# A change to a kernel

A Trainium2 kernel in raw Bass. Each change is traced through the code before it is run; then its result is given, and at the end why.

## The inputs

The reference program's inputs, by name, type and shape:

~~~text
x: float32 [16, 64, 512]
ctx_4096: float32 [16, 64, 512]
pos_BxS2: int32 [16, 64]
mask_BxSxS2_ik0: int32 [16, 64, 64]
L0_attn_w_attn: float32 [512, 1536]
L0_attn_b_attn: float32 [1536]
L0_attn_w_proj: float32 [512, 512]
L0_attn_b_proj: float32 [512]
L0_xattn_Wq: float32 [512, 4096]
L0_xattn_Wk: float32 [512, 1024]
L0_xattn_Wv: float32 [512, 1024]
L0_xattn_Wo: float32 [4096, 512]
L0_ffn_base_W: float32 [512, 512]
L0_ffn_router_W: float32 [8, 512]
L0_ffn_lora_A: float32 [8, 512, 16]
L0_ffn_lora_B: float32 [8, 16, 512]
L1_attn_wq: float32 [4096, 512]
L1_attn_wk: float32 [1024, 512]
L1_attn_wv: float32 [1024, 512]
L1_attn_wo: float32 [512, 4096]
L1_xattn_Wq: float32 [512, 512]
L1_xattn_bq: float32 [512]
L1_xattn_Wk: float32 [512, 512]
L1_xattn_bk: float32 [512]
L1_ffn_gate_q: int32 [1376, 512]
L1_ffn_gate_scale: float32 [1376]
L1_ffn_gate_A: float32 [512, 32]
L1_ffn_gate_B: float32 [32, 1376]
L1_ffn_up_q: int32 [1376, 512]
L1_ffn_up_scale: float32 [1376]
L1_ffn_up_A: float32 [512, 32]
L1_ffn_up_B: float32 [32, 1376]
L1_ffn_down_q: int32 [512, 1376]
L1_ffn_down_scale: float32 [512]
L1_ffn_down_A: float32 [1376, 32]
L1_ffn_down_B: float32 [32, 512]
~~~

## The kernel

This version passes the check below. Parts that the changes do not touch are left out, as marked.

~~~python
import math
from contextlib import ExitStack
import concourse.bass as bass
import numpy as np
from concourse import mybir
F32 = mybir.dt.float32
F32R = mybir.dt.float32r
I32 = mybir.dt.int32
U32 = mybir.dt.uint32
ALU = mybir.AluOpType
ACT = mybir.ActivationFunctionType
AXX = mybir.AxisListType.X
P = 128
B, S, D = 16, 64, 512
TOK = B * S
NT = TOK // P
KC = D // P
HALF = TOK // 2
NH, HD = 32, 128
KVH = 8
GROUP = NH // KVH
NPAIR = KVH // 2
A_HD = D // NH
WINDOW = S + TOK + S
EXPERTS, RANK = 8, 16
INNER, LR_RANK = 1376, 32
NI = -(-INNER // P)
# ... lines 28 to 33 left out
def f32(ap):
    return ap.bitcast(F32)
def build_program(nc, io):
    ctx = ExitStack()
    def sb(stack, name, shape, dt=F32):
        return stack.enter_context(nc.sbuf_tensor("sb_" + name, shape, dt))
    def sem(name):
        return ctx.enter_context(nc.semaphore(name))
# ... lines 42 to 46 left out
    bankA = [ctx.enter_context(nc.psum_tensor(f"bankA{i}", [P, 512], F32)) for i in range(2)]
    bankT = [ctx.enter_context(nc.psum_tensor(f"bankT{i}", [P, 512], F32)) for i in range(2)]
    bankY = [ctx.enter_context(nc.psum_tensor(f"bankY{i}", [P, 512], F32)) for i in range(2)]
    bankO = ctx.enter_context(nc.psum_tensor("bankO", [P, 2, 512], F32))
# ... lines 51 to 59 left out
    def product(out, pairs, start=True, stop=True):
# ... lines 61 to 63 left out
    def three(lhs, rhs):
        return [(lhs[0], rhs[0]), (lhs[0], rhs[1]), (lhs[1], rhs[0])]
    def window(kt, b, *lead):
        at = S + b * S - (S if b % 2 == 0 else 0)
# ... lines 68 to 77 left out
    def ln_roots(act, n, g):
        first, end = LN_GROUPS[g]
        act.wait_ge(ln_mean, n * NT + end)
        nc.scalar.activation(rstd[:, first:end], moments[:, first:end, 1], ACT.Sqrt, bias=epsilon[:]).then_inc(ln_sqrt, 1)
# ... lines 82 to 110 left out
    def ln_low_parts(dve, n, tiles=range(NT)):
# ... lines 112 to 115 left out
    def ln_high_parts(act, n, tiles=range(NT)):
# ... lines 117 to 120 left out
    def ln_tensor(pe, n, tiles=range(4, NT)):
        for t in tiles:
# ... lines 123 to 125 left out
            for k in range(KC):
                done = nc.tensor.transpose(ln_banks[t][:, k * P:(k + 1) * P], xtok[:, t, k * P:(k + 1) * P], ident[:])
# ... lines 128 to 155 left out
    y_ready = sem("A_yready"); y_done = sem("A_ydone")
    with ExitStack() as mem:
# ... lines 158 to 161 left out
        V = sb(mem, "AV", [P, KC, B, P])
# ... lines 163 to 175 left out
        pt = [sb(mem, f"Apt{i}", [P, D]) for i in range(2)]
# ... lines 177 to 199 left out
        with nc.Block() as block:
# ... lines 201 to 232 left out
            def _(pool):
# ... lines 234 to 236 left out
                for n, x in enumerate(order):
# ... lines 238 to 250 left out
                    nc.gpsimd.tensor_tensor(dst[1], at, f32(dst[0]), ALU.subtract).then_inc(w_low, 1)
# ... lines 252 to 265 left out
            def _(pe):
                for k in range(KC):
                    pe.wait_ge(in_low, k + 1)
                    for i in range(4):
                        if k == 0 and i < 2:
                            pe.wait_ge(w_low, order.index(("qk", i)) + 1)
                        done = product(kqbank[i], three([w[:, i % 2, k, :] for w in wqk], [w[:, k, i // 2 * HALF:(i // 2 + 1) * HALF] for w in xT]), start=k == 0, stop=k == KC - 1)
                        if k == KC - 1:
                            done.then_inc(a_ready, 1)
                def values(t):
                    if t >= 2:
                        v_drained(pe, t - 2)
                    for k in range(KC):
                        if t == 0:
                            pe.wait_ge(w_low, order.index(("v", k)) + 1)
                        done = product(bankT[t % 2][:], three([w[:, k, t * P:(t + 1) * P] for w in xT], [w[:, k, :] for w in wbig]), start=k == 0, stop=k == KC - 1)
                    done.then_inc(a_ready, 1)
                def project(c, i, chunks):
# ... lines 284 to 292 left out
                    done = product(bankY[a][:], [x for k in chunks for x in three([w[:, a, k, :] for w in wqk], [w[:, k, cols] for w in xT])],
                                   start=0 in chunks, stop=KC - 1 in chunks)
                    if KC - 1 in chunks:
                        done.then_inc(a_ready, 1)
                def scores(n):
# ... lines 298 to 303 left out
                    for a in range(2):
                        done = nc.tensor.matmul(bankA[n % 2][:, a * 256:(a + 1) * 256], qz[h][:, pr, 2 * a:2 * a + 2, :].rearrange("p f s -> p (f s)"),
                                                kd[h][:, 2 * pr + a].rearrange("p j k -> p (j k)"), start=True, stop=True)
                    done.then_inc(s_ready, 1)
                def attend(n):
                    c, bp_ = n // NT, n % NT
                    if n == 0:
                        pe.wait_ge(v_zero, 2)
                        v_drained(pe, 3)
                        v_drained(pe, NT - 1)
                        pe.wait_ge(k_moved, 6)
                        pe.wait_ge(q_done, 6)
                    if n >= LAST_CHUNK + 2:
                        pe.wait_ge(o_low, n - 1 - LAST_CHUNK)
                    elif n >= 2:
                        pe.wait_ge(o_done, n - 1)
                    pe.wait_ge(pt_done, n + 1)
                    for a in range(2):
                        for e in range(2):
                            for jj in range(2):
                                b, m = 2 * bp_ + e, jj + (0 if a == e else 2)
                                at = (2 * a + jj) * P + e * S
                                done = nc.tensor.matmul(bankO[32 * m:32 * m + 32, n % 2, e * S:(e + 1) * S], V[:, c, b, 32 * m:32 * m + 32],
                                                        pt[n % 2][:, at:at + S], start=True, stop=True)
                    done.then_inc(o_ready, 1)
# ... lines 329 to 337 left out
                def output_last(t):
                    pe.wait_ge(o_low, t + 1)
                    product(bankY[t % 2][:], three([w[:, KC - 1, :] for w in oS[t % 2]], [w[:, KC - 1, :] for w in wbig]), start=False).then_inc(y_ready, 1)
# ... lines 341 to 345 left out
                for n in range(UNITS):
                    pe.wait_ge(st["prob"], n + 1)
                    if n >= 2:
                        pe.wait_ge(pt_done, n - 1)
                    else:
                        v_drained(pe, NT - 2 + n)
                    for i in range(4):
                        done = nc.tensor.transpose(bankT[n % 2][:, i * P:(i + 1) * P], sc[n % 3][:, 2 * i:2 * i + 2, :].rearrange("p j k -> p (j k)"), ident[:])
                    done.then_inc(t_ready, 1)
# ... lines 355 to 366 left out
            def _(act):
                for k in range(KC):
                    act.wait_ge(in_xT[k], 16)
                    nc.scalar.activation(xT[0][:, k, :], rawx[:, k, :], ACT.Copy).then_inc(in_high, 1)
                def values(t):
                    act.wait_ge(a_ready, 4 + t + 1)
                    for e in range(2):
                        for j, rows in enumerate((LOW, HIGH)):
                            nc.scalar.activation(V[rows, :, 2 * t + e, :].rearrange("p c (m j d) -> p c m j d", j=2, d=A_HD)[:, :, :, j, :],
                                                 bankT[t % 2][e * S:(e + 1) * S].rearrange("p (c m j d) -> p c m j d", c=KC, j=2, d=A_HD)[:, :, :, j, :],
                                                 ACT.Copy).then_inc(v_late, 1)
                def keys(c, h):
# ... lines 379 to 388 left out
                    for j in range(4):
                        nc.scalar.activation(kd[h][:, :, j, :], kt[:].rearrange("p r e s -> p (r e) s"), ACT.Copy, scale=own[:, j:j + 1]).then_inc(k_done, 1)
# ... lines 391 to 402 left out
                def move(n):
                    c, t = n // NT, n % NT
                    act.wait_ge(o_ready, n + 1)
                    src = bankO[:, n % 2, 0:P]
                    if n < LAST_CHUNK:
                        nc.scalar.activation(V[:, c - 1, t, :] if c else first_o[:, t, :], src, ACT.Identity, bias=bv[:, c:c + 1]).then_inc(o_done, 1)
                    else:
                        if t >= 2:
                            act.wait_ge(y_ready, t - 1)
                        nc.scalar.activation(oS[t % 2][0][:, c, :], src, ACT.Identity, bias=bv[:, c:c + 1]).then_inc(o_high, 1)
                def split_early(t):
                    if t >= 2:
                        act.wait_ge(y_ready, t - 1)
                    act.wait_ge(o_done, LAST_CHUNK - NT + t + 1)
                    nc.scalar.activation(oS[t % 2][0][:, 0, :], first_o[:, t, :], ACT.Copy).then_inc(e_high, 1)
                    nc.scalar.activation(oS[t % 2][0][:, 1:KC - 1, :], V[:, 0:KC - 2, t, :], ACT.Copy).then_inc(e_high, 1)
# ... lines 419 to 429 left out
                for n in range(UNITS):
                    act.wait_ge(t_ready, n + 1)
                    if n >= 2:
                        act.wait_ge(o_ready, n - 1)
                    nc.scalar.activation(pt[n % 2][:], bankT[n % 2][:], ACT.Copy).then_inc(pt_done, 1)
                    if n:
                        move(n - 1)
                    if n == UNITS - 2:
                        ln_roots(act, 0, 0)
# ... lines 439 to 448 left out
            def _(dve):
                nc.vector.memset(v_blocks(LOW, 1), 0.0).then_inc(v_zero, 1)
                for k in range(KC):
                    dve.wait_ge(in_high, k + 1)
                    nc.vector.tensor_tensor(xT[1][:, k, :], rawx[:, k, :], f32(xT[0][:, k, :]), ALU.subtract).then_inc(in_low, 1)
                def values(t):
                    dve.wait_ge(a_ready, 4 + t + 1)
                    for e in range(2):
                        for j, rows in enumerate((LOW, HIGH)):
                            nc.vector.tensor_copy(V[rows, :, 2 * t + e, :].rearrange("p c (m j d) -> p c m j d", j=2, d=A_HD)[:, :, :, j, :],
                                                  bankT[t % 2][e * S:(e + 1) * S].rearrange("p (c m j d) -> p c m j d", c=KC, j=2, d=A_HD)[:, :, :, j, :]).then_inc(v_early, 1)
                def front(n):
# ... lines 461 to 470 left out
                    nc.vector.tensor_tensor(s3, s3, mx[:, n % 2, :].unsqueeze(2).to_broadcast([P, HEADS, S]), ALU.subtract).then_inc(st["sub"], 1)
# ... lines 472 to 481 left out
                def low_early(t):
                    dve.wait_ge(e_high, 2 * (t + 1))
                    if t >= 2:
                        dve.wait_ge(y_ready, t - 1)
                    nc.vector.tensor_tensor(oS[t % 2][1][:, 0, :], first_o[:, t, :], f32(oS[t % 2][0][:, 0, :]), ALU.subtract).then_inc(e_low, 1)
                    nc.vector.tensor_tensor(oS[t % 2][1][:, 1:KC - 1, :], V[:, 0:KC - 2, t, :], f32(oS[t % 2][0][:, 1:KC - 1, :]), ALU.subtract).then_inc(e_low, 1)
                def low_last(t):
                    dve.wait_ge(o_high, t + 1)
                    nc.vector.scalar_tensor_tensor(oS[t % 2][1][:, KC - 1, :], bankO[:, t % 2, 0:P], bv[:, KC - 1:KC], f32(oS[t % 2][0][:, KC - 1, :]),
                                                   ALU.add, ALU.subtract).then_inc(o_low, 1)
                    dve.wait_ge(o_low, t + 1)
                def residual(t):
                    dve.wait_ge(y_ready, t + 1)
                    dve.wait_ge(pbias, t + 1)
                    nc.vector.tensor_tensor(xtok[:, t, :], xtok[:, t, :], bankY[t % 2][:], ALU.add).then_inc(y_done, 1)
                    dve.wait_ge(y_done, t + 1)
                    ln_follow(dve, 0, t)
# ... lines 499 to 507 left out
                for n in range(UNITS):
# ... lines 509 to 513 left out
                    if LAST_CHUNK < n < UNITS - 1:
                        residual(n - LAST_CHUNK - 1)
                low_last(NT - 1)
                residual(NT - 2)
                residual(NT - 1)
    SLOTS = 2 * NT
    KEYS_AT = SLOTS - 3
    VALUES_AT = {10: 4, 12: 5, 14: 6, 15: 7}
    def slot_banks(u, final):
        banks = []
        if u + 2 < SLOTS or not final:
            banks.append(("S", u + 2))
        if u in VALUES_AT and not final:
            banks.append(("V", VALUES_AT[u]))
        if u + 6 < SLOTS or not final:
            banks.append(("Q", u + 6))
        if u == KEYS_AT and not final:
            banks += [("K", n) for n in range(4, 8)]
        return banks
    def late(u):
        return u % 4 == 2
    START = [("V", n) for n in range(4)] + [("K", n) for n in range(4)] + [("Q", n) for n in range(4)] + [("Q", 4), ("S", 0), ("S", 1), ("Q", 5)]
    TURN = [x for u in range(SLOTS) for x in slot_banks(u, False)]
    LAST = [x for u in range(SLOTS) for x in slot_banks(u, True)]
# ... lines 538 to 543 left out
    class Part:
        def __init__(self, it, order, blocks):
            started = order is not START
            self.it, self.order, self.blocks, self.final = it, order, blocks, order is LAST
            self.banks, self.qks, self.weights = it * TURN_BANKS, it * TURN_QK, it * len(TURN_BLOCKS)
# ... lines 549 to 560 left out
        def unit(self, u):
            return self.it * SLOTS + u
    assert not any(len(x) % 2 for x in (START, TURN, LAST, START_BLOCKS, TURN_BLOCKS, LAST_BLOCKS))
    group_names = ("w_high", "w_low", "padded", "a_ready", "swapped", "roped", "turned", "qk_done", "v_done",
                   "t_ready", "pt_done", "o_ready", "o_high", "o_low", "wo_used", "y_ready", "y_done")
    group_sems = [raw_of["G"], softmax_stages("G")] + [sem("G_" + name) for name in group_names]
    tabled = sem("G_tabled"); flipped = sem("G_flipped"); bounded = sem("G_bounded"); in_bound = sem("G_inbound")
    def grouped_attention(tag, norm, first, source, rope, following):
        w_raw, st, w_high, w_low, padded, a_ready, swapped, roped, turned, qk_done, v_done, \
            t_ready, pt_done, o_ready, o_high, o_low, wo_used, y_ready, y_done = group_sems
        final = first + NPAIR - 1
        with ExitStack() as mem:
            with ExitStack() as early:
                sb(early, f"{tag}rows", [P, NT, 2 * P])
                mask = sb(early, f"{tag}mask", [P, NT, P], I32); hidden = sb(early, f"{tag}hidden", [P, NT, P])
            qT = sb(mem, f"{tag}qT", [P, B, GROUP, S])
            wk = [sb(mem, f"{tag}wk{i}", [P, 2, KC, HD], F32R) for i in range(2)]
            wv = [sb(mem, f"{tag}wv{i}", [P, KC, 2 * HD], F32R) for i in range(2)]
            wq = [sb(mem, f"{tag}wq{i}", [P, GROUP, KC, HD], F32R) for i in range(2)]
            wo = [sb(mem, f"{tag}wo{i}", [P, GROUP, D], F32R) for i in range(2)]
            kt = sb(mem, f"{tag}kt", [P, 2, WINDOW])
            V = sb(mem, f"{tag}V", [P, NT, 2 * HD])
            sc = [sb(mem, f"{tag}sc{i}", [P, 2, 2, S]) for i in range(4)]
            pt = [sb(mem, f"{tag}pt{i}", [P, GROUP * S]) for i in range(2)]
            oT = [[sb(mem, f"{tag}oT{i}{p}", [P, GROUP, 2, S], F32R) for p in range(2)] for i in range(2)]
            mx = sb(mem, f"{tag}mx", [P, 2, 4]); sm = sb(mem, f"{tag}sm", [P, 2, 4]); ri = sb(mem, f"{tag}ri", [P, 2, 4])
            if rope:
                sw = [sb(mem, f"{tag}sw{i}", [P, HALF]) for i in range(2)]
                table = sb(mem, f"{tag}table", [P, 2, TOK]); bound = sb(mem, f"{tag}bound", [P, NT, P])
            else:
                bound = sb(mem, f"{tag}bound", [P, P])
            bound_of = lambda u: bound[:, u % NT, :] if rope else bound[:]
            def halves(pair, pattern):
                flat = [w[:].rearrange(pattern) for w in pair]
                return [[f[:, i * BLK:(i + 1) * BLK] for f in flat] for i in range(2)]
            dst = {"k": [w[:].rearrange("p h k n -> p (h k n)") for w in wk], "v": [w[:].rearrange("p k n -> p (k n)") for w in wv]}
# ... lines 597 to 602 stand in the diff
                    turn(Part(it, TURN, TURN_BLOCKS))
                turn(Part(final, LAST, LAST_BLOCKS))
            with nc.Block() as block:
                @block.sync
                def _(sp):
                    if rope:
                        sp.dma_start(mask[:], io["mask"]).then_inc(in_bound, 16)
                    else:
                        sp.dma_start(bound[:], io["causal"]).then_inc(in_bound, 16)
                    def load(part):
                        for n in range(len(part.blocks)):
                            at = part.weights + n
                            if part.order is START and n < NRAW:
# ... lines 616 to 622 left out
                def _(pool):
                    part = Part(first, START, START_BLOCKS)
                    for n, name in enumerate(START_BLOCKS):
# ... lines 626 to 628 left out
                        nc.gpsimd.tensor_tensor(dst[name][1], raw[n % 2][:], f32(dst[name][0]), ALU.subtract).then_inc(w_low, 1)
# ... lines 630 to 632 left out
                def _(pe):
                    if first == 0:
                        pe.sem_inc(wo_used, 1)
                    ln_tensor(pe, norm)
                    def flip(*tiles):
                        for t in tiles:
                            if t >= 2:
                                pe.wait_ge(tabled, t - 1)
                            for i in range(2):
                                done = nc.tensor.transpose(bankO[:, t % 2, i * P:(i + 1) * P], table_rows[:, t, i * P:(i + 1) * P], ident[:])
                            done.then_inc(flipped, 1)
                    def wait_drained(part, x):
                        kind, n = x
                        if kind == "S":
                            pe.wait_ge(st["masked"], part.unit(n) + 1)
                        elif kind == "V":
                            pe.wait_ge(v_done, part.it * 4 + n + 1)
                        else:
                            pe.wait_ge(roped if rope else qk_done, part.qk(x) + 1)
                    def take(part, x):
# ... lines 653 to 655 left out
                        elif part.order is not START:
                            wait_drained(part, ("Q", 5) if at else ("S", 1))
                            if at == 0:
                                wait_drained(part, ("V", 3))
                        return bankA[part.buffer(x)]
                    def project(part, x):
                        bank, (kind, n) = take(part, x), x
                        if part.order is START and not (rope and kind in "KV"):
                            tiles = {"V": max(2 * n + 2, 4), "K": NT // 2 * (n % 2 + 1), "Q": NT // 2 * (n // 4 + 1), "S": NT // 2}[kind]
                            pe.wait_ge(ln_low, norm * NT + tiles)
                        if kind == "K":
# ... lines 667 to 670 left out
                            cols = slice(n % 2 * HALF, (n % 2 + 1) * HALF)
                            done = product(bank[:], [x for k in range(KC) for x in three([w[:, n // 2 % 2, k, :] for w in wk], [s[:, k, cols] for s in source])])
                        elif kind == "Q":
                            if n % 8 in (0, 2):
                                pe.wait_ge(w_low, part.block({0: "q0", 2: "q1", 8: "q0", 10: "q1", 16: "q2", 18: "q3"}[n]))
                            cols = slice(n // 4 % 2 * HALF, (n // 4 % 2 + 1) * HALF)
                            done = product(bank[:], [x for k in range(KC) for x in three([w[:, n % 4, k, :] for w in wq], [s[:, k, cols] for s in xT])])
                        elif kind == "V":
                            if n % 4 == 0:
                                pe.wait_ge(w_low, part.block("v"))
                            for t in (n % 4 * 2, n % 4 * 2 + 1):
                                done = product(bank[:, t % 2 * 256:t % 2 * 256 + 256],
                                               [x for k in range(KC) for x in three([s[:, k, t * P:(t + 1) * P] for s in source], [w[:, k, :] for w in wv])])
                        else:
                            t, j = n % NT, n // NT % 2
                            if n % 4 == 0:
                                needed = ("K", 7) if n == SLOTS else ("Q", n // NT * 8 + (3 if t == 0 else 7))
                                pe.wait_ge(qk_done, part.qk(needed) + 1)
                            for hp in range(2):
                                for b in range(2):
                                    at = (hp * 2 + b) * P
                                    done = nc.tensor.matmul(bank[:, at:at + P], qT[:, 2 * t + b, 2 * hp:2 * hp + 2, :].rearrange("p h q -> p (h q)"),
                                                            window(kt, 2 * t + b, slice(None), j), start=True, stop=True)
                        done.then_inc(a_ready, 1)
                    def output(part, u):
                        if u % NT == 0:
                            pe.wait_ge(w_low, part.block("o3" if u else "o1"))
                        pe.wait_ge(o_low, part.unit(u) + 2)
                        pe.wait_ge(y_done, part.unit(u) + 1)
                        pairs = [x for h in range(GROUP) for x in three([o[:, h].rearrange("p b q -> p (b q)") for o in oT[u % 2]], [w[:, h, :] for w in wo])]
                        if u % NT == NT - 1:
                            product(bankY[u % 2][:], pairs[:len(pairs) // 2], stop=False).then_inc(wo_used, 1)
# ... lines 703 to 708 stand in the diff
                        for x in START:
                            if rope and x == ("V", 0):
                                pe.wait_ge(ln_low, norm * NT + 4)
                            if rope and x[0] == "V":
                                flip(2 * x[1], 2 * x[1] + 1)
                            project(part, x)
                    def turn(part):
                        for u in range(SLOTS):
                            banks = slot_banks(u, part.final)
                            pe.wait_ge(st["prob"], part.unit(u) + 1)
                            pe.wait_ge(pt_done, part.unit(u) + 1)
                            for hp in range(2):
                                done = nc.tensor.transpose(bankT[u % 2][:, hp * P:(hp + 1) * P], sc[u % 4][:, hp].rearrange("p b k -> p (b k)"), ident[:])
# ... lines 722 to 743 stand in the diff
                def projected(u, final):
                    return [("Q", u + 5)] * (u % NT > 0 and (u + 5 < SLOTS or not final)) + [("K", n) for n in range(4, 8) if u == KEYS_AT + 1 and not final]
                def projected_last(u, final):
                    return [("Q", u + 6)] * (u % NT == NT - 1 and (u + 6 < SLOTS or not final))
                def half_of(x):
                    kind, n = x
                    h = n % 2 if kind == "K" else n // 4 % 2
                    if kind == "K":
                        return kt[:, n // 2 % 2, S + h * HALF:S + h * HALF + HALF].rearrange("p (b s) -> p b s", s=S), h
                    return qT[:, h * B // 2:(h + 1) * B // 2, n % 4, :], h
                @block.scalar
                def _(act):
                    ln_high_parts(act, norm)
                    if first == 0:
                        act.sem_inc(pt_done, 2)
                    def queries_or_keys(part, x):
                        act.wait_ge(a_ready, part.bank(x) + 1)
                        if rope:
                            if part.order is not START or only_qk(START).index(x) >= 2:
                                act.wait_ge(qk_done, part.qk(x) - 1)
                            for i in range(2):
                                nc.scalar.activation(sw[part.swap(x)][64 * i:64 * i + 64, :], bankA[part.buffer(x)][64 - 64 * i:P - 64 * i, :], ACT.Copy).then_inc(swapped, 1)
                        else:
                            nc.scalar.activation(half_of(x)[0], bankA[part.buffer(x)][:].rearrange("p (b s) -> p b s", s=S), ACT.Copy).then_inc(qk_done, 1)
                    def values(part, n):
                        act.wait_ge(a_ready, part.bank(("V", n)) + 1)
                        i = n % 4 * 2
                        nc.scalar.activation(V[:, i:i + 2, :].rearrange("p t n -> p (t n)"), bankA[part.buffer(("V", n))][:], ACT.Copy).then_inc(v_done, 1)
                    def exp(part, u):
                        act.wait_ge(st["sub"], part.unit(u) + 1)
                        flat = sc[u % 4][:].rearrange("p a b k -> p (a b k)")
                        nc.scalar.activation(flat, flat, ACT.Exp, scale=HD ** -0.5).then_inc(st["exp"], 1)
                    def weights_high(part, name):
# ... lines 777 to 779 left out
                        if name in ("o0", "o2"):
                            act.wait_ge(wo_used, part.it * 2 + (1 if name == "o0" else 2))
                        elif name in ("o1", "o3"):
                            act.wait_ge(y_done, part.it * SLOTS + (2 if name == "o1" else NT + 2))
# ... lines 784 to 787 left out
                        nc.scalar.activation(dst[name][0], raw[n % 2][:], ACT.Copy).then_inc(w_high, 1)
                    def start(part):
                        for x in START:
                            if x[0] == "V":
                                values(part, x[1])
                            elif x[0] == "S":
# ... lines 794 to 798 left out
                    def turn(part):
                        for u in range(SLOTS):
                            banks = projected(u, part.final)
                            if len(banks) > 1:
                                for x in banks:
                                    queries_or_keys(part, x)
                            if u % NT == 0:
                                weights_high(part, "o2" if u else "o0")
                            act.wait_ge(t_ready, part.unit(u) + 1)
                            nc.scalar.activation(pt[u % 2][:], bankT[u % 2][:, 0:GROUP * S], ACT.Copy).then_inc(pt_done, 1)
                            if u % NT == 0:
                                weights_high(part, "o3" if u else "o1")
                            if late(u - 1) and (u + 1 < SLOTS or not part.final):
# ... lines 812 to 830 stand in the diff
                @block.vector
                def _(dve):
                    ln_low_parts(dve, norm)
                    if first == 0:
                        dve.sem_inc(o_low, 1)
                        dve.sem_inc(y_done, 2)
                    dve.wait_ge(in_bound, 16 * (first // NPAIR + 1))
                    if rope:
                        def to_table(*tiles):
                            for t in tiles:
                                dve.wait_ge(flipped, t + 1)
                                nc.vector.tensor_copy(table[:, :, t * P:(t + 1) * P], bankO[:, t % 2, 0:2 * P].rearrange("p (a c) -> p a c", a=2)).then_inc(tabled, 1)
                        to_table(0, 1)
                        nc.vector.tensor_scalar(hidden[:], mask[:], 0, -1.0e9 * HD ** 0.5, ALU.is_equal, ALU.mult).then_inc(bounded, 1)
# ... lines 845 to 852 left out
                    def rotate(part, *banks):
                        for x in banks:
                            to, h = half_of(x)
                            half, b = slice(h * HALF, (h + 1) * HALF), sw[part.swap(x)]
# ... lines 857 to 865 left out
                    def front(part, u):
# ... lines 867 to 869 left out
                        nc.vector.tensor_tensor(s3, bankA[part.buffer(("S", u))][:].rearrange("p (a c) -> p a c", a=2)[:, :, S:S + P],
                                                bound_of(u).unsqueeze(1).to_broadcast([P, 2, P]), ALU.min).then_inc(st["masked"], 1)
                        yield
                        dve.wait_ge(st["masked"], part.unit(u) + 1)
                        nc.vector.tensor_reduce(mx[:, u % 2, :], s4, AXX, ALU.max).then_inc(st["max"], 1)
                        yield
                        dve.wait_ge(st["max"], part.unit(u) + 1)
                        nc.vector.tensor_tensor(s4, s4, mx[:, u % 2, :].unsqueeze(2).to_broadcast([P, 4, S]), ALU.subtract).then_inc(st["sub"], 1)
                    def back(part, u):
                        s4 = sc[u % 4][:].rearrange("p a b k -> p (a b) k")
                        dve.wait_ge(st["exp"], part.unit(u) + 1)
                        nc.vector.tensor_reduce(sm[:, u % 2, :], s4, AXX, ALU.add).then_inc(st["sum"], 1)
                        yield
                        dve.wait_ge(st["sum"], part.unit(u) + 1)
                        nc.vector.reciprocal(ri[:, u % 2, :], sm[:, u % 2, :]).then_inc(st["inv"], 1)
                        yield
                        dve.wait_ge(st["inv"], part.unit(u) + 1)
                        nc.vector.tensor_tensor(s4, s4, ri[:, u % 2, :].unsqueeze(2).to_broadcast([P, 4, S]), ALU.mult).then_inc(st["prob"], 1)
                    def residual(part, u):
                        t = u % NT
                        dve.wait_ge(y_ready, part.unit(u) + 1)
                        nc.vector.tensor_tensor(xtok[:, t, :], xtok[:, t, :], bankY[u % 2][:], ALU.add).then_inc(y_done, 1)
                        if part.final and u >= NT:
                            dve.wait_ge(y_done, part.unit(u) + 3)
                            ln_follow(dve, norm + 1, t)
                    def weights_low(part, name):
# ... lines 896 to 899 left out
                        nc.vector.tensor_tensor(dst[name][1], raw[n % 2][:], f32(dst[name][0]), ALU.subtract).then_inc(w_low, 1)
                    def start(part):
                        if rope:
                            in_turns(rotate(part, *only_qk(START)[:8]))
                        in_turns(rotate(part, ("Q", 4)) if rope else None, front(part, 0))
                        in_turns(front(part, 1), back(part, 0))
                        if rope:
                            in_turns(rotate(part, ("Q", 5)))
                    def turn(part):
                        for u in range(SLOTS):
                            banks = projected(u, part.final)
                            scores = front(part, u + 2) if u + 2 < SLOTS or not part.final else None
                            if u % NT == 0:
                                weights_low(part, "o2" if u else "o0")
# ... lines 914 to 924 stand in the diff
                                weights_low(part, SPLIT_AT[u])
# ... lines 926 to 931 stand in the diff
                                residual(part, u)
                    run(dve, start, turn)
    grouped_attention("B", 0, 0, cT, True, (raw_of["C"], [(raw[0][:], io["war"]), (raw[1][:], io["wb"][:, 0:BLK])]))
    def block_loader(sp, blocks, raw, w_raw, w_low):
        for n, (src, rows, cols, *_) in enumerate(blocks):
            if n >= NRAW:
                sp.wait_ge(w_low, n - NRAW + 1)
                sp.dma_start(raw[n % NRAW][0:rows, 0:cols], src).then_inc(w_raw[n % NRAW], 16)
    def split_block(pool, n, rows, cols, dst, raw, w_raw, w_high, w_low):
        src = raw[n % NRAW][0:rows, 0:cols]
        pool.wait_ge(w_raw[n % NRAW], 16 * (n // NRAW + 1))
        high_part(dst[0], src).then_inc(w_high, 1)
        pool.wait_ge(w_high, n + 1)
        nc.gpsimd.tensor_tensor(dst[1], src, f32(dst[0]), ALU.subtract).then_inc(w_low, 1)
    w_raw = raw_of["C"]; w_high = sem("C_whigh"); w_low = sem("C_wlow")
    small = sem("C_small"); a_ready = sem("C_aready"); a_done = sem("C_adone"); route = sem("C_route"); route_exp = sem("C_rexp")
    t_ready = sem("C_tready"); m_high = sem("C_mhigh"); m_low = sem("C_mlow"); y_ready = sem("C_yready"); y_done = sem("C_ydone")
    ER = EXPERTS * RANK
    with ExitStack() as mem:
# ... lines 951 to 954 left out
        earlier = sb(mem, "Cearlier", [P, EXPERTS, EXPERTS])
# ... lines 956 to 958 left out
        ybank = [bankY[0][:], bankY[1][:], bankO[:, 0, :], bankO[:, 1, :]]
# ... lines 960 to 963 left out
        with nc.Block() as block:
# ... lines 965 to 970 left out
            def _(pool):
                for n, (_, rows, cols, dst) in enumerate(blocks):
                    split_block(pool, n, rows, cols, dst, raw, w_raw, w_high, w_low)
            @block.tensor
            def _(pe):
                tok = lambda t: slice(t * P, (t + 1) * P)
                ln_tensor(pe, 1)
                pe.wait_ge(w_low, 1)
                for t in range(NT):
# ... lines 980 to 982 left out
                    product(bankA[t % 2][:, 0:256], [x for k in range(KC) for x in three([s[:, k, tok(t)] for s in xT], [w[:, k, :] for w in war])]).then_inc(a_ready, 1)
                def dense(t):
                    if t >= 4:
                        pe.wait_ge(y_done, t - 3)
                    product(ybank[t % 4], [x for k in range(KC) for x in three([s[:, k, tok(t)] for s in xT], [w[:, k, :] for w in wb])], stop=False)
                def experts(t):
                    product(ybank[t % 4], three([m[:, tok(t)] for m in mT], [w[:] for w in wup]), start=False).then_inc(y_ready, 1)
# ... lines 990 to 994 left out
                for t in range(NT):
                    done = nc.tensor.transpose(bankT[t // 4][:, t % 4 * P:(t % 4 + 1) * P], mid[:, t, :], ident[:])
                    if t % 4 == 3:
                        done.then_inc(t_ready, 1)
# ... lines 999 to 1010 left out
            def _(act):
                ln_high_parts(act, 1)
                for t in range(NT):
                    act.wait_ge(a_ready, t + 1)
                    nc.scalar.activation(mid[:, t, :], bankA[t % 2][:, 0:ER], ACT.Copy).then_inc(a_done, 1)
                    nc.scalar.activation(lg[:, t, :], bankA[t % 2][:, ER:ER + EXPERTS], ACT.Copy).then_inc(a_done, 1)
                act.wait_ge(route, 2)
                nc.scalar.activation(pr[:].rearrange("p t e -> p (t e)"), pr[:].rearrange("p t e -> p (t e)"), ACT.Exp).then_inc(route_exp, 1)
                for h in range(2):
                    act.wait_ge(t_ready, h + 1)
                    nc.scalar.activation(mT[0][:, h * HALF:(h + 1) * HALF], bankT[h][:], ACT.Copy).then_inc(m_high, 1)
                ln_roots(act, 2, 0)
                ln_rest(act, 2)
            def add(dve, t):
                dve.wait_ge(y_ready, t + 1)
# ... lines 1026 to 1029 left out
            def _(dve):
                ln_low_parts(dve, 1)
                wide = lambda v: v[:].unsqueeze(2).to_broadcast([P, NT, EXPERTS])
                pairs = [P, NT, EXPERTS, EXPERTS]
# ... lines 1034 to 1041 left out
                nc.vector.tensor_tensor(pr[:], lg[:], wide(top), ALU.subtract).then_inc(route, 1)
# ... lines 1043 to 1047 left out
                other, own = pr[:].unsqueeze(2).to_broadcast(pairs), pr[:].unsqueeze(3).to_broadcast(pairs)
# ... lines 1049 to 1060 left out
                for h in range(2):
                    dve.wait_ge(m_high, h + 1)
                    nc.vector.tensor_tensor(mT[1][:, h * HALF:(h + 1) * HALF], bankT[h][:], f32(mT[0][:, h * HALF:(h + 1) * HALF]), ALU.subtract).then_inc(m_low, 1)
# ... lines 1064 to 1068 left out
    t_ready = sem("E_tready"); p_high = sem("E_phigh"); p_low = sem("E_plow"); y_ready = sem("E_yready"); y_done = sem("E_ydone")
    with ExitStack() as mem:
# ... lines 1071 to 1083 left out
        with nc.Block() as block:
# ... lines 1085 to 1091 left out
            def _(pool):
                for n, (_, rows, cols, dst) in enumerate(blocks):
                    split_block(pool, n, rows, cols, dst, raw, w_raw, w_high, w_low)
            @block.tensor
            def _(pe):
                def pieces(*numbers):
                    for n in numbers:
# ... lines 1099 to 1107 left out
                        cols = slice(h * HALF, (h + 1) * HALF)
                        product(bankA[n % 2][:], [x for k in range(KC) for x in three([w[:, m, k, :] for w in w2[a]], [s[:, k, cols] for s in (xT, cT)[a]])]).then_inc(a_ready, 1)
                def scores(u):
                    pe.wait_ge(q_done, 8 * (u + 1))
                    for j in range(4):
                        tok = slice((4 * u + j) * P, (4 * u + j + 1) * P)
                        done = product(bankO[:, u, j * P:(j + 1) * P], [(qk[0][:, m, tok], qk[1][:, m, tok]) for m in range(KC)])
                    done.then_inc(s_ready, 1)
                def flip(u):
                    pe.wait_ge(st["prob"], u + 1)
                    for j in range(4):
                        done = nc.tensor.transpose(bankT[u][:, j * P:(j + 1) * P], sc[u][:, j, :], ident[:])
                    done.then_inc(t_ready, 1)
                def attend(*tiles):
                    for t in tiles:
                        if t == 0:
                            pe.wait_ge(w_low, 8)
                        pe.wait_ge(p_low, t // 4 + 1)
                        if t >= 2:
                            pe.wait_ge(y_done, t - 1)
                        product(bankY[t % 2][:], three([p[:, t, :] for p in pT], [f[:, t, :] for f in ft])).then_inc(y_ready, 1)
# ... lines 1129 to 1143 left out
            def _(act):
# ... lines 1145 to 1153 left out
                def high(u):
                    act.wait_ge(t_ready, u + 1)
                    nc.scalar.activation(pT[0][:, 4 * u:4 * u + 4, :].rearrange("p t k -> p (t k)"), bankT[u][:], ACT.Copy).then_inc(p_high, 1)
# ... lines 1157 to 1168 left out
            def _(dve):
                wide = lambda u: mx[:, u, :].unsqueeze(2).to_broadcast([P, 4, P])
                def front(u):
                    dve.wait_ge(s_ready, u + 1)
                    nc.vector.tensor_tensor(sc[u][:], bankO[:, u, :].rearrange("p (t k) -> p t k", t=4), same[:].unsqueeze(1).to_broadcast([P, 4, P]), ALU.min).then_inc(st["masked"], 1)
# ... lines 1174 to 1176 left out
                    nc.vector.tensor_tensor(sc[u][:], sc[u][:], wide(u), ALU.subtract).then_inc(st["sub"], 1)
# ... lines 1178 to 1184 left out
                def low(u):
                    dve.wait_ge(p_high, u + 1)
                    part = [p[:, 4 * u:4 * u + 4, :].rearrange("p t k -> p (t k)") for p in pT]
                    nc.vector.tensor_tensor(part[1], bankT[u][:], f32(part[0]), ALU.subtract).then_inc(p_low, 1)
                def residual(*tiles):
                    for t in tiles:
                        dve.wait_ge(y_ready, t + 1)
                        nc.vector.tensor_tensor(xtok[:, t, :], xtok[:, t, :], bankY[t % 2][:], ALU.add).then_inc(y_done, 1)
                        dve.wait_ge(y_done, t + 1)
                        ln_follow(dve, 4, t, early=1)
# ... lines 1195 to 1210 left out
    y_ready = sem("F_yready"); y_scaled = sem("F_yscaled"); y_sum = sem("F_ysum"); y_done = sem("F_ydone")
    NU = NI * 2
    with ExitStack() as mem:
# ... lines 1214 to 1239 left out
        with nc.Block() as block:
# ... lines 1241 to 1247 left out
            def _(pool):
                for n, (_, rows, cols, kind, dst, i) in enumerate(blocks):
# ... lines 1250 to 1252 left out
                    elif kind == "pairs":
# ... lines 1254 to 1257 left out
                        nc.gpsimd.tensor_tensor(dst[1], wide, f32(dst[0]), ALU.subtract).then_inc(w_low, 1)
                    elif kind == "stack":
# ... lines 1260 to 1263 left out
                        nc.gpsimd.tensor_tensor(dst[low], src[low], f32(dst[low]), ALU.subtract).then_inc(w_low, 1)
# ... lines 1265 to 1272 left out
            def _(pe):
                ln_tensor(pe, 4)
                pe.wait_ge(w_low, 1)
                for h in range(2):
                    cols = slice(h * HALF, (h + 1) * HALF)
                    pe.wait_ge(ln_low, 4 * NT + NT // 2 * (h + 1))
                    product(bankO[0:2 * LR_RANK, h, :], [x for k in range(KC) for x in three([w[:, k, :] for w in a_gu], [s[:, k, cols] for s in xT])]).then_inc(lr_ready, 1)
# ... lines 1280 to 1294 left out
                for last in (False, True):
# ... lines 1296 to 1299 left out
                    for h in range(2):
                        cols = slice(h * HALF, (h + 1) * HALF)
                        done = product(bankA[h][0:2 * LR_RANK, :], [(a_d[:, i].rearrange("p a n -> p (a n)"), s[:, i, cols]) for i in ([NI - 1] if last else range(NI - 1)) for s in hT],
                                       start=not last, stop=last)
                        if last:
                            done.then_inc(d_ready, 1)
                pe.wait_ge(w_low, len(blocks))
                for t in range(NT):
# ... lines 1308 to 1313 left out
                    nc.tensor.matmul(bankT[t % 2][:], stack[0][:, tok], b_d[:], start=True, stop=True).then_inc(y_ready, 1)
            R0, R1, R2 = (slice(LR_RANK * i, LR_RANK * (i + 1)) for i in range(3))
            @block.scalar
            def _(act):
                ln_high_parts(act, 4)
                act.wait_ge(small, 34)
                for h in range(2):
                    cols = slice(h * HALF, (h + 1) * HALF)
                    act.wait_ge(lr_ready, h + 1)
                    for dst, src in ((stack[0][R0, cols], R0), (stack[0][R2, cols], R0), (stack[1][R1, cols], R1), (stack[1][R2, cols], R1)):
                        nc.scalar.activation(dst, bankO[src, h, :], ACT.Copy, scale=LR).then_inc(lr_high, 1)
                for n in range(NU):
# ... lines 1326 to 1329 left out
                    nc.scalar.activation(gs[h], sets[h][0], ACT.Copy, scale=scale[:, 0, i:i + 1]).then_inc(scaled, 1)
# ... lines 1331 to 1333 left out
                    nc.scalar.activation(us[h][:], sets[h][3], ACT.Copy).then_inc(scaled, 1)
# ... lines 1335 to 1337 left out
                    nc.scalar.activation(hT[0][:, i, h * HALF:(h + 1) * HALF], us[h][:], ACT.Copy).then_inc(h_high, 1)
                for h in range(2):
                    cols = slice(h * HALF, (h + 1) * HALF)
                    act.wait_ge(d_ready, h + 1)
                    nc.scalar.activation(us[h][R0, :], bankA[h][R1, :], ACT.Copy, scale=LR).then_inc(d_moved, 1)
                for h in range(2):
                    cols = slice(h * HALF, (h + 1) * HALF)
                    act.wait_ge(d_sum, h + 1)
                    for dst in (R0, R2):
                        nc.scalar.activation(stack[0][dst, cols], us[h][R0, :], ACT.Copy).then_inc(lr_high, 1)
# ... lines 1348 to 1421 left out
        for it in range(NPAIR):
# ... lines 1423 to 1475 left out
~~~

## The check

Each version is built for the chip and then run in the instruction-level simulator with its race detector on. The run must end, and the outputs must be finite and agree with the reference within bounds. A version can fail by a data race, a semaphore race, a deadlock, NaN or inf, wrong values, a read of memory that it has not written, or a refusal by the build. The simulator fills memory that was never written with NaN and refuses most reads of bytes that still belong to an earlier tile.

## Change 1, to the kernel above

~~~diff
--- before.py
+++ after.py
@@ -597,6 +597,8 @@
             for i, (q, o) in enumerate(zip(halves(wq, "p h k n -> p (h k n)"), halves(wo, "p h n -> p (h n)"))):
                 dst[f"q{i}"] = dst[f"q{i + 2}"] = q
                 dst[f"o{i}"] = dst[f"o{i + 2}"] = o
+            def side(b):
+                return slice(b * GROUP * S, (b + 1) * GROUP * S)
             def run(engine, start, turn):
                 start(Part(first, START, START_BLOCKS))
                 with engine.Fori(first, final) as it:
@@ -703,6 +705,17 @@
                             product(bankY[u % 2][:], pairs[len(pairs) // 2:], start=False).then_inc(y_ready, 1)
                         else:
                             product(bankY[u % 2][:], pairs).then_inc(y_ready, 1)
+                    def attend(part, u):
+                        if u < NT:
+                            pe.wait_ge(v_done, part.it * 4 + u // 2 + 1)
+                        pe.wait_ge(pt_done, part.unit(u) + 3)
+                        pe.wait_ge(o_low, part.unit(u))
+                        for i in range(2):
+                            for v, b in ((u - 1, i), (u, 1 - i)):
+                                rows = slice(S * b, S * b + S)
+                                done = nc.tensor.matmul(bankO[:, v % 2, side(b)], V[rows, v % NT, v // NT * HD:(v // NT + 1) * HD], pt[v % 2][rows, :], start=True, stop=True)
+                                if i:
+                                    done.then_inc(o_ready, 1)
                     def start(part):
                         if rope:
                             pe.wait_ge(gathered, 16 * NT)
@@ -722,22 +735,18 @@
                             done.then_inc(t_ready, 1)
                             if banks and banks[0][0] == "S" and not late(u):
                                 project(part, banks[0])
-                            if late(u):
-                                output(part, u - 1)
-                            if u < NT and u % 2 == 0:
-                                pe.wait_ge(v_done, part.it * 4 + u // 2 + 1)
-                            pe.wait_ge(pt_done, part.unit(u) + 3)
-                            pe.wait_ge(o_low, part.unit(u) + 1)
-                            for b in range(2):
-                                rows = slice(S * b, S * b + S)
-                                done = nc.tensor.matmul(bankO[:, b, 0:GROUP * S], V[rows, u % NT, u // NT * HD:(u // NT + 1) * HD], pt[u % 2][rows, :], start=True, stop=True)
-                            done.then_inc(o_ready, 1)
-                            if u % NT and not late(u):
-                                output(part, u - 1)
+                            ending = part.final and u == SLOTS - 1
+                            if u % NT >= 2 and not ending:
+                                output(part, u - 2)
+                            if u % 2:
+                                attend(part, u)
+                            if ending:
+                                output(part, u - 2)
                             for x in banks:
                                 if x[0] != "S" or late(u):
                                     project(part, x)
                             if u % NT == NT - 1:
+                                output(part, u - 1)
                                 output(part, u)
                     run(pe, start, turn)
                     ln_tensor(pe, norm + 1, EARLY)
@@ -812,19 +821,21 @@
                                 exp(part, u + 1)
                             if len(banks) == 1:
                                 queries_or_keys(part, banks[0])
-                            act.wait_ge(o_ready, part.unit(u) + 1)
-                            nc.scalar.activation(oT[u % 2][0][:].rearrange("p h b q -> p b h q"),
-                                                 bankO[:, :, 0:GROUP * S].rearrange("p b (h q) -> p b h q", h=GROUP), ACT.Copy).then_inc(o_high, 1)
                             if not late(u) and (u + 2 < SLOTS or not part.final):
                                 exp(part, u + 2)
+                            for v in (u - 1, u) if u % 2 else ():
+                                if part.final and u == SLOTS - 1 and v == u:
+                                    ln_roots(act, norm + 1, 0)
+                                    act.wait_ge(y_ready, part.unit(u - 2) + 1)
+                                act.wait_ge(o_ready, part.unit(v) + 1)
+                                nc.scalar.activation(oT[v % 2][0][:].rearrange("p h b q -> p b h q"),
+                                                     bankO[:, v % 2, :].rearrange("p (b h q) -> p b h q", b=2, h=GROUP), ACT.Copy).then_inc(o_high, 1)
                             if u in VALUES_AT and not part.final:
                                 values(part, VALUES_AT[u])
                             if u in SPLIT_AT:
                                 weights_high(part, SPLIT_AT[u])
                             for x in projected_last(u, part.final):
                                 queries_or_keys(part, x)
-                            if part.final and u == SLOTS - 2:
-                                ln_roots(act, norm + 1, 0)
                             if part.final and u == SLOTS - 1:
                                 ln_rest(act, norm + 1)
                     run(act, start, turn)
@@ -914,11 +925,12 @@
                             in_turns(rotate(part, *banks) if rope and banks else None,
                                      None if late(u) else scores,
                                      back(part, u + 1) if u + 1 < SLOTS or not part.final else None)
-                            if u % NT >= 2:
-                                residual(part, u - 2)
-                            dve.wait_ge(o_high, part.unit(u) + 1)
-                            nc.vector.tensor_tensor(oT[u % 2][1][:].rearrange("p h b q -> p b h q"), bankO[:, :, 0:GROUP * S].rearrange("p b (h q) -> p b h q", h=GROUP),
-                                                    f32(oT[u % 2][0][:]).rearrange("p h b q -> p b h q"), ALU.subtract).then_inc(o_low, 1)
+                            if u % NT >= 3:
+                                residual(part, u - 3)
+                            for v in (u - 1, u) if u % 2 else ():
+                                dve.wait_ge(o_high, part.unit(v) + 1)
+                                nc.vector.tensor_tensor(oT[v % 2][1][:].rearrange("p h b q -> p b h q"), bankO[:, v % 2, :].rearrange("p (b h q) -> p b h q", b=2, h=GROUP),
+                                                        f32(oT[v % 2][0][:]).rearrange("p h b q -> p b h q"), ALU.subtract).then_inc(o_low, 1)
                             if u % NT == 0:
                                 weights_low(part, "o3" if u else "o1")
                             if u in SPLIT_AT:
@@ -926,6 +938,7 @@
                             if late(u):
                                 in_turns(scores)
                             if u % NT == NT - 1:
+                                residual(part, u - 2)
                                 residual(part, u - 1)
                                 if rope:
                                     in_turns(rotate(part, *projected_last(u, part.final)))
~~~

### Trace

1. Hunks, with NT = 8, SLOTS = 16, GROUP = 4, S = 64; U stands for `part.unit(u)`.
- Hunk 1: new `side(b)`, columns b·256 to b·256+256.
- Hunk 2: new PE `attend(part, u)`: four matmuls for units u-1 and u into `bankO[:, v % 2, side(b)]`; waits on `v_done`, `pt_done`, `o_low`; two `o_ready` increments.
- Hunk 3: PE `turn`: `output(u-2)`, `attend` on odd u, `output(u-1)` and `output(u)` at the end of each half; touches bankY, oT, `y_done`, `y_ready`.
- Hunk 4: ScalarE copies bankO to `oT[v % 2][0]` for two units on odd u, after `exp`; `ln_roots` moves to u = 15 with a `y_ready` wait.
- Hunk 5: VectorE writes `oT[v % 2][1]` for two units on odd u; `residual(u-3)`.
- Hunk 6: extra `residual(u-2)` at the end of each half.

2. Shapes. bankO is [128, 2, 512] fp32, so `bankO[:, i, :]` is one 2 KiB bank. The output is 128 partitions × 256 columns, lhsT is `V[rows, ...]` 64 × 128, rhs is `pt[rows, :]` 64 × 256. The readers split 512 columns as b=2, h=4, q=64, matching `side(b)` and the `p b h q` view of oT. `start=True` clears bits, not data, so the first side survives the second matmul. All operands fit.

3. Semaphore offsets. `pt_done` starts at 2, so unit w copied means w+3. `o_low` starts at 1, so unit w subtracted means w+2. `y_done` starts at 2, so residual w done means w+3. `o_ready`, `o_high`, `y_ready` give w+1.

4. `attend` inputs. `pt_done >= U+3` covers pt of u and, through ScalarE's FIFO, of u-1. At u = 1, `v_done >= it*4+1` is the copy of V tiles 0 and 1; at u = 7, `it*4+4` covers tiles 6 and 7. For odd u, u-1 and u share `u // 2` and `u // NT`. `o_low >= U` means unit U-2 subtracted; VectorE does U-3 just before it, and each follows its `o_high`. Both banks are drained; at U = 1 the seed of 1 meets it.

5. Matmul order inside `attend`. i=0: (u-1, b=0), (u, b=1). i=1: (u-1, b=1), (u, b=0). For odd u:
- M1: bank 0, columns 0-255, rows 0-63.
- M2: bank 1, columns 256-511, rows 64-127.
- M3: bank 0, columns 256-511, rows 64-127, increments `o_ready`.
- M4: bank 1, columns 0-255, rows 0-63, increments `o_ready`.
The increments come in unit order: U after M3, U+1 after M4. The Trainium skill, "TensorE: Matmul & The Clock Gate", states that matmuls start and end in program order, so M3's completion covers M1 and M4's covers M2. ScalarE reading bank 0 while M4 writes bank 1 is a different bank.

6. Do two row tiles write one bank unsynchronised? Rows 0-63 and rows 64-127 are different row tiles, by the operands' start partition. Before the change each b had its own bank, `bankO[:, b, 0:GROUP * S]`. Now M1 and M3 both write bank 0 on all four quadrants from different row tiles, and M2 and M4 do so in bank 1. No wait stands between them. The Trainium skill, "PSUM — Partial Sum Buffer", states that different row tiles cannot access one bank at the same time, that software must synchronise them, and that such writes from row tiles of one tiling mode into one bank × quadrant raise the collision error at 4 or more fp32 columns per matmul.

7. Does the interleave close it? M3 uses the same row tile as M2, and M2 starts after M1 in program order. On silicon M3 has to stream after M2 in its tile, and M2 ends no earlier than M1, which argues that M1 has finished streaming when M3 begins. For M2 and M4: M4 starts after M3 starts, M3 follows M2 in the same tile, so M4 also begins after M2 has streamed. The order is ABBA in row tile and ABAB in bank; the only adjacent pairs of different tiles, M1/M2 and M3/M4, use different banks. This rests on same-tile serialisation, with drain overlapping the next fill, and not on a semaphore. The Trainium skill does not say whether one matmul in between is sufficient. The point stays open as a possible bank conflict.

8. pt reuse. ScalarE overwrites `pt[(u + 1) % 2]` at even u+1 after its own `act.wait_ge(o_ready, part.unit(v) + 1)` for v = u at odd u, so M4 has completed. At the following odd unit the same wait lies earlier in the queue. Closed by that wait.

9. oT high overwrite. At odd u ScalarE writes oT[0][0] and oT[1][0]; the last readers are `output(u-3)`, issued at turn u-1, and `output(u-2)`, issued at turn u before `attend`. `o_ready` from M3 comes after both. At u = 1 and 9 the readers were issued at the end of the previous half, also earlier. In the ending turn, `output(13)` is issued after `attend(15)` and reads oT[1]; ScalarE's write for v = 15 is held by `act.wait_ge(y_ready, part.unit(u - 2) + 1)`, which is output 13 complete. The write for v = 14 goes to oT[0], last read by `output(12)` at u = 14. VectorE's low writes follow `o_high`, so they inherit the order.

10. Output and residual counts. Per half, PE issues outputs 0..5 at u = 2..7, then 6 and 7: eight, in order. In the ending turn: 13, 14, 15. VectorE issues residuals 0..4 at u = 3..7, then 5, 6 and the existing `residual(part, u)`: eight, in order. `output(w)` waits `y_done >= w+1`, residual w-2 done, the last reader of `bankY[w % 2]`.

11. Deadlock, middle trips. PE turn 2: `output(0)` needs `o_low >= 2`, from VectorE turn 1, which needs `attend(1)`, already issued. PE turn 4: `output(2)` needs residual 0, VectorE turn 3, which needs `output(0)`. PE turn 5: `output(3)` needs residual 1 at VectorE turn 4; ahead of it stand `front(6)`, whose S bank is projected in PE turn 4, and `back(5)`, needing `exp(5)` from ScalarE turn 3. At late u = 2, `exp(4)` runs in ScalarE turn 3 after the pt copy and needs `front(4)` at the end of VectorE turn 2; PE turn 3 starts with a wait for `prob` of 3, from `exp(3)` in turn 1. No cycle.

12. Deadlock, end of half. PE turn 7: `output(5)` needs residual 3 (VectorE turn 6); `attend(7)`; `output(6)` needs `o_low` of 6 and residual 4, both in VectorE turn 7, residual 4 first; `output(7)` needs residual 5, which needs `output(5)`. `weights_high("o1")` waits `y_done >= it*16+2`, residual of the last unit of the prior turn, count unchanged.

13. Ending turn. `output(13)` needs residual 11 (VectorE turn 14) and `o_low` of 13, both available. `ln_roots` waits `ln_mean` up to the end of group 0; `LN_GROUPS` and `ln_follow` are left out. The old position, ScalarE turn 14, had residuals through 13 (tile 5) reachable. At the new position VectorE does residual 12 at the head of turn 15, needing only `output(12)` from turn 14, and it stalls on `o_high` of 15 only afterwards. Tiles 0 to 4 are reachable there, so the wait can likely be met.

14. V overwrite. `values(4)` at u = 10 rewrites tiles 0 and 1, last read by `attend(9)`; ScalarE waited `o_ready` for 9 in turn 9. At u = 15, `values(7)` follows the `o_ready` wait for 15. Ordered.

15. Forecast. Counts, buffer reuse and waits close on printed lines. The riskiest new access is M3 into bank 0 after M1 from another row tile, separated only by the loop order `for v, b in ((u - 1, i), (u, 1 - i))`. If that order counts as synchronisation the version passes; if not, the first `attend` reports a bank conflict on every schedule. No semaphore orders the two writes, and the stated rule asks software for one, so a PSUM bank conflict is forecast, with a pass the close alternative.

Verdict before the run: it fails with a data race (chance of passing: 47 in 100).

### Result

The version failed with a data race.

~~~text
PsumBankConflict: PSUM bank conflict (core 0): PE WRITE(bankO) and the earlier PE WRITE(bankO) both use PSUM bank 6, partitions 0-31, and nothing orders them: the earlier instruction is PE instruction #1129 and engine PE is only synchronized with PE instructions through #1124. PSUM collision: two Tensor Engine matmuls from different row tiles (stationary operands at SBUF partitions 0 and 64, tiling mode 64x128) write the same PSUM bank quadrant (partitions 0-127 and 0-127) without ordering. The PE array runs different row tiles of one tiling mode concurrently; on trn2 this is NRT error 1004 (PSUM_COLLISION) at 4 or more fp32 columns per matmul and silently wrong sums at 1-2 columns.
Prior Instruction I-2823 :  PE Matmult wait:S[G_o_low]>=R[PE_tmp_2770] out=[dt.float32@bankO_set:[[1024, 128], [1, 256]]] in=[dt.float32@sb_Bpt0_set:[[256, 64], [1, 256]], dt.float32@sb_BV_set:[[2048, 64], [1, 128]]] start_tensor_calc=True stop_tensor_calc=True tile_size=(64, 128) tile_position=(0, 0) 
Current Instruction I-2825 :  PE Matmult out=[dt.float32@bankO_set+256:[[1024, 128], [1, 256]]] in=[dt.float32@sb_Bpt0_set+16384:[[256, 64], [1, 256]], dt.float32@sb_BV_set+131072:[[2048, 64], [1, 128]]] start_tensor_calc=True stop_tensor_calc=True tile_size=(64, 128) tile_position=(64, 0)  update:S[G_o_ready]++1
~~~

## Trying a fix

Steps 6 and 7 found this fault. I-2823 is M1 and I-2825 is M3, at tile positions (0, 0) and (64, 0), both in bank 6. PE is synchronized only through #1124, before #1129, so M2 gives no order. Tying each bank to one row tile removes the pair without a wait.

~~~diff
--- before.py
+++ after.py
@@ -714,5 +714,5 @@
                             for v, b in ((u - 1, i), (u, 1 - i)):
                                 rows = slice(S * b, S * b + S)
-                                done = nc.tensor.matmul(bankO[:, v % 2, side(b)], V[rows, v % NT, v // NT * HD:(v // NT + 1) * HD], pt[v % 2][rows, :], start=True, stop=True)
+                                done = nc.tensor.matmul(bankO[:, b, side(v % 2)], V[rows, v % NT, v // NT * HD:(v // NT + 1) * HD], pt[v % 2][rows, :], start=True, stop=True)
                                 if i:
                                     done.then_inc(o_ready, 1)
@@ -828,7 +828,7 @@
                                     ln_roots(act, norm + 1, 0)
                                     act.wait_ge(y_ready, part.unit(u - 2) + 1)
-                                act.wait_ge(o_ready, part.unit(v) + 1)
+                                act.wait_ge(o_ready, part.unit(u) + 1)
                                 nc.scalar.activation(oT[v % 2][0][:].rearrange("p h b q -> p b h q"),
-                                                     bankO[:, v % 2, :].rearrange("p (b h q) -> p b h q", b=2, h=GROUP), ACT.Copy).then_inc(o_high, 1)
+                                                     bankO[:, :, side(v % 2)].rearrange("p b (h q) -> p b h q", h=GROUP), ACT.Copy).then_inc(o_high, 1)
                             if u in VALUES_AT and not part.final:
                                 values(part, VALUES_AT[u])
@@ -929,6 +929,6 @@
                                 residual(part, u - 3)
                             for v in (u - 1, u) if u % 2 else ():
-                                dve.wait_ge(o_high, part.unit(v) + 1)
-                                nc.vector.tensor_tensor(oT[v % 2][1][:].rearrange("p h b q -> p b h q"), bankO[:, v % 2, :].rearrange("p (b h q) -> p b h q", b=2, h=GROUP),
+                                dve.wait_ge(o_high, part.unit(u) + 1)
+                                nc.vector.tensor_tensor(oT[v % 2][1][:].rearrange("p h b q -> p b h q"), bankO[:, :, side(v % 2)].rearrange("p b (h q) -> p b h q", h=GROUP),
                                                         f32(oT[v % 2][0][:]).rearrange("p h b q -> p b h q"), ALU.subtract).then_inc(o_low, 1)
                             if u % NT == 0:
~~~

Rows 0-63 now write only bank 0 of bankO and rows 64-127 only bank 1; units take different columns. Each reader touches both banks, so ScalarE waits for M4 and VectorE for both copies, which keeps the engines apart. In the ending turn the second copy needs output 13, which needs only residual 11 and earlier subtractions, so no cycle appears. The moved ln_roots, resting on left-out lines, is the main remaining risk. Chance of passing: 86 in 100.

The patched version passed the check.

The run confirms that a row tile per bank inside `attend` passes with the simulator's race detector on; the patched version was not run on a chip. The patch cures the fault, for M2 and M4 too. It gives up the bank per unit, ScalarE's first copy beside M4 and VectorE's first subtraction beside the second copy. "which needs only residual 11 and earlier subtractions" is too narrow: output 13 also stands behind `attend(15)`.

## Why change 1 failed

The rule that decides the case comes from the Trainium skill, "PSUM — Partial Sum Buffer": different row tiles may not access one bank at the same time, and software must synchronise them. Before the change, `bankO[:, b, 0:GROUP * S]` protected these lines, one bank per row tile.

On a chip, overlapping writes raise error 1004 at 256 columns. Whether the intervening matmul prevents overlap stays open; not run.

The trace in hindsight. Step 6 decided it. Step 7 left open whether the interleave suffices; the first run settles that the checker does not accept it, and settles nothing about the chip. Step 7's same-tile serialisation was an inference, not a stated rule. Steps 8 to 12 hold for counts and buffer reuse on the printed lines. Step 13 rested on the left-out `LN_GROUPS` and `ln_follow`; the patched version keeps `ln_roots` in the last turn, before the `y_ready` wait, and its run ends.

To carry over. When a change remaps the PSUM outputs of matmuls whose operands start at different partitions (0 and 64), list the bank and row tile of each matmul. Within one tiling mode, each PSUM bank quadrant needs a single row tile, or a wait or an explicit drain between the tiles; disjoint columns and an interleaved issue order did not pass the race detector.
